# A change to a kernel

A Trainium2 kernel in raw Bass. Each change is traced through the code before it is run; then its result is given, and at the end why.

## The inputs

The reference program's inputs, by name, type and shape:

~~~text
x: float32 [1250, 512]
src: int32 [41250]
dst: int32 [41250]
edge_attr_8: float32 [41250, 8]
L0_gnn_ln_g: float32 [512]
L0_gnn_ln_b: float32 [512]
L0_gnn_Wq: float32 [512, 512]
L0_gnn_bq: float32 [512]
L0_gnn_Wk: float32 [512, 512]
L0_gnn_bk: float32 [512]
L0_gnn_Wv: float32 [512, 512]
L0_gnn_bv: float32 [512]
L0_gnn_W1: float32 [512, 512]
L0_gnn_b1: float32 [512]
L0_gnn_W2: float32 [512, 512]
L0_gnn_b2: float32 [512]
L0_mix_Wq: float32 [512, 512]
L0_mix_bq: float32 [512]
L0_mix_Wk: float32 [512, 512]
L0_mix_bk: float32 [512]
L0_mix_Wv: float32 [512, 512]
L0_mix_bv: float32 [512]
L0_mix_Wp: float32 [512, 512]
L0_mix_bp: float32 [512]
~~~

## The kernel

This version passes the check below. Parts that the changes do not touch are left out, as marked.

~~~python
import concourse.bass as bass
from concourse import mybir
from contextlib import ExitStack
F32 = mybir.dt.float32
BF16 = mybir.dt.bfloat16
I32 = mybir.dt.int32
U32 = mybir.dt.uint32
ALU = mybir.AluOpType
ACT = mybir.ActivationFunctionType
AX = mybir.AxisListType
N, D, H = 1250, 512, 8
HD = D // H
E = 41250
P = 125
NT = N // P
T = E // P
KC = D // 128
# ... lines 18 to 20 left out
ROW = 2 + H
G = 3
SG = 15
NG = T // G
NS = T // SG
# ... lines 26 to 28 left out
HV = HD + 1
BIG = 3.0e38
# ... lines 31 to 37 left out
class Count:
    def __init__(self, eng, sem):
        self.eng, self.sem, self.n, self.adds = eng, sem, 0, 0
    def inc(self, instruction):
        instruction.then_inc(self.sem, 1)
        self.n = self.n + 1
        self.adds += 1
    def link(self, instruction):
        self.inc(instruction)
        self.eng.wait_ge(self.sem, self.n)
# ... lines 48 to 69 left out
def past(s, n):
    return s >= n if isinstance(s, int) else True
def gps_layer(nc, x, src, dst, w_edge, ln_g, ln_b, Wq, bq, Wk, bk, Wv, bv, W1, b1, W2, b2,
              mWq, mbq, mWk, mbk, mWv, mbv, mWp, mbp, out, dbg=None):
    ctx = ExitStack()
    with ctx:
        ctx.enter_context(nc.allow_non_contiguous_dma(reason="columns of biases; rows of edges"))
        def sb(name, shape, dt=F32):
            return ctx.enter_context(nc.sbuf_tensor(name, shape, dt))
        def sem(name):
            return ctx.enter_context(nc.semaphore(name))
        def dram(name, shape):
            return nc.dram_tensor(name, shape, F32).ap()
        sorted_rows = dram("sorted_rows", [E, ROW])
        score_tab = dram("score_tab", [N * N, H])
        prob_tab = dram("prob_tab", [N * N, H])
        sorted_probs = dram("sorted_probs", [E, H + 1])
        XN = sb("XN", [P, NT, D])
        V1 = sb("V1", [P, NT, H, HV])
        W = [sb(f"W{i}", [128, KC, D]) for i in range(3)]
        KQ = sb("KQ", [128, 10000])
        XR = sb("XR", [128, 15600])
        ident = sb("ident", [128, 128])
# ... lines 93 to 98 left out
        bias_row = [sb(f"bias_row{i}", [P, D]) for i in range(3)]
        cols = sb("cols", [128, 6, KC])
        qbias = sb("qbias", [128, KC])
        minus1 = sb("minus1", [128, 1])
        eps_c = sb("eps_c", [128, 1])
# ... lines 104 to 109 stand in the diff
        relu_out = sb("relu_out", [P, 2 * G, 128], BF16)
        rank = [sb(f"rank{i}", [P, G]) for i in range(2)]
# ... lines 112 to 115 left out
        mv = sb("mv", [P, 2])
        rstd = sb("rstd", [P, 2])
        ta = [sb(f"ta{i}", [P, D]) for i in range(2)]
        tb = [sb(f"tb{i}", [128, KC, 128]) for i in range(2)]
        tc = sb("tc", [P, D])
        payr = [sb(f"payr{i}", [P, SG, ROW]) for i in range(2)]
# ... lines 122 to 127 stand in the diff
        QT = KQ[:, 5000:10000].rearrange("p (k n) -> p k n", k=KC)
        QM = KT
        hist = XR[0:CAT, 0:HI * T].rearrange("p (h t) -> p h t", h=HI)
        hist_flat = XR[0:LO, 0:HI * T]
        cum = XR[0:LO, 3640:3640 + HI * T + 1]
        baseA = XR[0:CAT, 8192:8192 + HI * T // 2].bitcast(BF16).rearrange("p (h t) -> p h t", h=HI)
        baseB = XR[0:CAT, 10010:10010 + HI * T // 2].bitcast(BF16).rearrange("p (h t) -> p h t", h=HI)
        qz = [XR[:, 11832 + 1000 * i:12832 + 1000 * i].rearrange("p (k b n) -> p k b n", k=KC, b=2) for i in range(2)]
        stage = [XR[0:P, 4096 * i:4096 * i + 4096] for i in range(2)]
        rows = XR[0:P, 0:T * ROW].rearrange("p (t c) -> p t c", c=ROW)
        Z0 = T * ROW
        zc = [XR[0:P, Z0 + 2640 * i:Z0 + 2640 * (i + 1)] for i in range(4)]
        score = zc[0].rearrange("p (t h) -> p t h", h=H)
        F0 = Z0 + 2640 * 4
        entry = XR[0:P, Z0 + 2640 * 2:Z0 + 2640 * 2 + T * (H + 1)].rearrange("p (t c) -> p t c", c=H + 1)
        flag = [XR[0:P, F0 + T * i:F0 + T * (i + 1)] for i in range(5)]
        halo = sb("halo", [P, 2, 2])
# ... lines 145 to 148 left out
        carry_in = sb("carry_in", [P, 4, H])
        cT = sb("cT", [H, 3, 128])
        PT = [KQ[0:P, 0:10000].rearrange("p (t o h) -> p t o h", t=NT, h=H),
              XR[0:P, 0:10000].rearrange("p (t o h) -> p t o h", t=NT, h=H)]
        def kq(i, shape):
            a = KQ[0:shape[0], 5000 + 520 * i:5000 + 520 * i + 512]
            return a
        km = KQ[0:P, 5000:5512]
        mt = KQ[0:P, 5520:6032]
        me = KQ[0:P, 6040:6552]
        vm = KQ[0:P, 6560:7080].rearrange("p (h c) -> p h c", h=H)
# ... lines 160 to 165 stand in the diff
            "edges_loaded", "weights_loaded", "x_loaded", "biases_loaded", "mix_weights_loaded",
            "proj_loaded", "w12_loaded", "mix_biases_loaded"))
# ... lines 168 to 170 left out
        s_d = sem("dve_chain")
# ... lines 172 to 185 left out
        s_bse = sem("base_gathered")
# ... lines 187 to 190 left out
        s_qk = sem("qkv_ready")
        s_qe = sem("q_evacuated")
        s_ve = sem("kv_evacuated")
# ... lines 194 to 197 left out
        s_st = [sem(f"score_stored{i}") for i in range(2)]
# ... lines 199 to 204 left out
        s_drain = [sem(f"drained{i}") for i in range(2)]
        s_soft = sem("probs_ready")
# ... lines 207 to 209 left out
        s_thr = sem("thresholds_ready")
        s_feedC = [sem(f"feedC{i}") for i in range(2)]
# ... lines 212 to 217 stand in the diff
        s_mexp = sem("mix_exp_ready")
        s_mk = sem("mix_kv_ready")
# ... lines 220 to 248 left out
        wv = lambda a: a.rearrange("(k p) n -> p k n", p=128)
        colv = lambda a: a.rearrange("(k p) -> p k", p=128)
        @block.sync
        def _(sp):
            for i, a in enumerate((src, dst)):
                sp.dma_start(XR[0:110, 4000 + 375 * i:4375 + 375 * i].bitcast(I32).rearrange("p (b q) -> p b q", b=3),
                             a.rearrange("(b r q) -> r b q", r=110, q=P)).then_inc(s_ldE, 16)
# ... lines 256 to 263 stand in the diff
                if past(g, 2):
                    sp.wait_ge(s_Adone[half], (g + (-half)) * (8 * SG))
                sp.dma_start(payr[half][:, :, 2:ROW], w_tiles[:, bass.ds(g * SG, SG), :]).then_inc(s_feed[half], 16)
                sp.wait_ge(s_pos, (g + 1) * (SG // G))
                sp.dma_start(payr[half][:, :, 0:2], od[:, bass.ds(g * SG, SG), :]).then_inc(s_feed[half], 16)
                sp.dma_start(idxr[half][:, :], pos[:, bass.ds(g * SG, SG)]).then_inc(s_feed[half], 16)
            steps(sp, NS, 2)(feed_a)
            for half in range(2):
                sp.wait_ge(s_Adone[half], 16 * SG * (NS // 2))
                sp.wait_ge(s_st[half], 16 * 15)
            sp.dma_start(rows, sorted_rows.rearrange("(p t) c -> p t c", t=T)).then_inc(s_rows, 16)
            sr = sorted_rows.rearrange("(p t) c -> p t c", t=T)
            sp.dma_start(halo[1:P, 0, :], sr[0:P - 1, T - 1, 0:2]).then_inc(s_rows, 16)
            sp.dma_start(halo[0:P - 1, 1, :], sr[1:P, 0, 0:2]).then_inc(s_rows, 16)
            sp.wait_ge(s_idxB, 1)
            idxB = flag[4].bitcast(U32)
            def drain(half, g):
                sp.dma_start(score[:, bass.ds(g * SG, SG), :],
                             payr[half][:, :, :].rearrange("p t c -> p (t c)")[:, 0:SG * H].rearrange("p (t h) -> p t h", h=H)).then_inc(s_drain[half], 16)
            def feed_b(g, half):
                if past(g, 2):
                    sp.wait_ge(s_Bdone[half], (g + (-half)) * (8 * SG))
                    drain(half, g + (-2))
                sp.dma_start(idxr[half][:, :], idxB[:, bass.ds(g * SG, SG)]).then_inc(s_feedB[half], 16)
            steps(sp, NS, 2)(feed_b)
            for half in range(2):
                sp.wait_ge(s_Bdone[half], 16 * SG * (NS // 2))
                drain(half, NS - 2 + half)
            sp.wait_ge(s_soft, 1)
            sp.dma_start(sorted_probs.rearrange("(p t) c -> p t c", t=T), entry).then_inc(s_ent, 16)
            sp.wait_ge(s_ent, 16)
            p_tiles = sorted_probs.rearrange("(t q) c -> q t c", q=P)
            def feed_c(g, half):
                if past(g, 2):
                    sp.wait_ge(s_Cdone[half], (g + (-half)) * (8 * SG))
                sp.dma_start(payr[half][:, :, 0:H + 1], p_tiles[:, bass.ds(g * SG, SG), :]).then_inc(s_feedC[half], 16)
            steps(sp, NS, 2)(feed_c)
            for half in range(2):
                sp.wait_ge(s_Cdone[half], 16 * SG * (NS // 2))
            sp.wait_ge(s_out, 16 * NT)
            sp.wait_ge(s_zero, 16 * ZD)
        @block.gpsimd
        def _(pool):
            pool.memset(ident[:, :], 0.0).then_inc(s_const, 1)
# ... lines 308 to 313 left out
            pool.memset(V1[:, :, :, HD:HV], 1.0).then_inc(s_const, 1)
            pool.memset(halo[:, :, :], -1.0).then_inc(s_const, 1)
# ... lines 316 to 335 left out
            def scatter_rows(g, half, done):
                for k in range(SG):
                    pool.indirect_dma_start(out=sorted_rows, out_offset=bass.IndirectOffsetOnAxis(ap=idxr[half][:, k:k + 1], axis=0),
                                            in_=payr[half][:, k, :], in_offset=None).then_inc(done, 16)
            stream(s_feed, 48, s_Adone, scatter_rows)
            for half in range(2):
                pool.wait_ge(s_st[half], 16 * 15)
            def gather_scores(g, half, done):
                wait_apart(s_drain[half], (g + (-half)) * 8 if past(g, 2) else None)
                ring = payr[half][:, :, :].rearrange("p t c -> p (t c)")
                for k in range(SG):
                    pool.indirect_dma_start(out=ring[:, k * H:(k + 1) * H], out_offset=None, in_=score_tab,
                                            in_offset=bass.IndirectOffsetOnAxis(ap=idxr[half][:, k:k + 1], axis=0)).then_inc(done, 16)
            stream(s_feedB, 16, s_Bdone, gather_scores)
            pool.wait_ge(s_zero, 16 * ZD)
            def insert_probs(g, half, done):
                for k in range(SG):
                    pool.indirect_dma_start(out=prob_tab, out_offset=bass.IndirectOffsetOnAxis(ap=payr[half][:, k, H:H + 1].bitcast(U32), axis=0),
                                            in_=payr[half][:, k, 0:H], in_offset=None,
                                            bounds_check=N * N - 1, oob_is_err=False).then_inc(done, 16)
            stream(s_feedC, 16, s_Cdone, insert_probs)
        @block.scalar
        def _(act):
            ch = Count(act, s_a)
            zt = prob_tab.rearrange("(p z) h -> p (z h)", p=P)
            def clear_table(i):
                act.dma_start(zt[:, bass.ds(i * (ZR * ZC), ZR * ZC)].rearrange("p (r z) -> p r z", z=ZC),
                              zero[:, :].unsqueeze(1).to_broadcast([P, ZR, ZC])).then_inc(s_zero, 16)
            def hist_evac(g, u):
                act.wait_ge(s_catH, g + 1)
                act.activation(hist[0:LO, :, bass.ds(g * G, G)].rearrange("p h t -> p t h"),
                               bank[u][0:LO, 0:G * HI].rearrange("p (t h) -> p t h", t=G), ACT.Copy).then_inc(s_hist, 1)
            steps(act, NG, 4, head=6)(hist_evac)
            act.wait_ge(s_const, 10)
            def ranks(g, half):
                act.wait_ge(s_eq, g + 1)
                if past(g, 2):
                    act.wait_ge(s_pos, g + (-1))
                for k in range(G):
                    act.activation(relu_out[:, half * G + k, 0:P], bank[2 + half][0:P, k * 128:k * 128 + P], ACT.Relu,
# ... lines 376 to 382 stand in the diff
                act.activation(rstd[:, r:r + 1], mv[:, 1:2], ACT.Sqrt, bias=eps_c[0:P, :]).then_inc(s_sq, 1)
            def qkv(t, half):
                more = not (isinstance(t, int) and t == NT - 1)
# ... lines 386 to 392 stand in the diff
                if more:
                    root(t + 1, 0)
# ... lines 395 to 401 stand in the diff
                for i in range(1, R1):
                    ranks(*g(i))
# ... lines 404 to 410 stand in the diff
            def scores(t, half):
                for c, (d0, dn) in enumerate(DC):
# ... lines 413 to 415 left out
                    if past(t, 1) or c == 2:
                        act.wait_ge(s_st[ring], (t + (-half)) * 24 + 16 * ((half * 3 + c) // 2))
# ... lines 418 to 422 left out
                            ranks(t * R2 + (R0 + NT * R1 + i), i % 2)
                    act.wait_ge(s_sa, s * 4 + 4)
# ... lines 425 to 430 stand in the diff
                act.wait_ge(s_xsT, t + 1)
# ... lines 432 to 437 stand in the diff
                act.activation(me, me, ACT.Exp).then_inc(s_mexp, 1)
# ... lines 439 to 447 stand in the diff
                    act.wait_ge(s_my, t)
                act.activation(tb[0][:, :, 0:P], bank[4][:, :].rearrange("p (k n) -> p k n", k=KC)[:, :, 0:P], ACT.Copy).then_inc(s_moe, 1)
            steps(act, NT, 2)(mix2)
            act.wait_ge(s_mye, NT)
            act.dma_start(bias_row[0][:, :], b2.partition_broadcast(P)).then_inc(s_ldb2, 16)
            act.wait_ge(s_zm, 1)
            act.activation(zc[2], zc[2], ACT.Exp).then_inc(s_ex, 1)
            pt = prob_tab.rearrange("(t p o) h -> p t (o h)", p=P, o=N)
            act.wait_ge(s_thr, 1)
            act.wait_ge(s_ent, 16)
            def load_probs(c, half):
                counts = [act.value_load(thr[0:1, bass.ds(c, 1), k:k + 1].rearrange("p a b -> p (a b)"), min_val=1, max_val=8 * SG * NS)
                          for k in range(2)]
                for k in range(2):
                    act.wait_ge(s_Cdone[k], counts[k])
                if past(c, 2):
                    act.wait_ge(s_pv, c + (-1))
                act.dma_start(PT[half].rearrange("p t o h -> p t (o h)"), pt[:, :, bass.ds(c * (P * H), P * H)]).then_inc(s_ptl[half], 16)
            def store(c):
# ... lines 467 to 473 stand in the diff
                act.dma_start(tc[:, :], x[bass.ds(c * P, P), :]).then_inc(s_xrl, 16)
                act.wait_ge(s_vT, c + 1)
                act.activation(tb[0][:, :, 0:P], bank[2][:, :].rearrange("p (k n) -> p k n", k=KC)[:, :, 0:P], ACT.Copy).then_inc(s_vTe, 1)
                act.wait_ge(s_y1, c + 1)
                for m in range(KC):
                    act.activation(tb[1][:, m, 0:P], bank[3][:, m * 128:m * 128 + P], ACT.Identity,
# ... lines 480 to 485 stand in the diff
        @block.tensor
        def _(pe):
            mm = nc.tensor.matmul
            pe.wait_ge(s_const, 13)
            pe.wait_ge(s_cast, 1)
            for a in range(2):
                for b in range(3):
                    last = nc.tensor.transpose(bank[a][0:P, b * 128:b * 128 + 110],
                                               KQ[0:110, 375 * (3 * 0 + a) + b * P:375 * a + (b + 1) * P], ident[0:110, 0:110])
            last.then_inc(s_edT, 1)
            def histogram(g, u):
                pe.wait_ge(s_cat, g + 1)
                if past(g, 4):
                    pe.wait_ge(s_hist, g + (-3))
                for k in range(G):
                    last = mm(bank[u][0:LO, k * HI:(k + 1) * HI], cat[u][:, k, 0:LO], cat[u][:, k, LO:CAT], start=True, stop=True)
                last.then_inc(s_catH, 1)
            steps(pe, NG, 4, head=6)(histogram)
            pe.wait_ge(s_tot, 1)
            mm(bank[6][0:LO, 0:HI], tri[:, :], small[:, 0, :], start=True, stop=False)
            mm(bank[6][0:LO, 0:HI], ones[:, :], small[:, 1, :], start=False, stop=True).then_inc(s_start, 1)
            pe.wait_ge(s_base, 1)
            def transpose_cat(g, u):
                tr = bank[u % 2][0:CAT, 0:G * 64].bitcast(BF16).rearrange("p (k n) -> p k n", k=G)
                pe.wait_ge(s_cat, NG + g + 1)
                if past(g, 2):
# ... lines 512 to 515 left out
            def ranking(g, u):
                half = u % 2
                pe.wait_ge(s_catT, g + 1)
                if past(g, 2):
                    pe.wait_ge(s_rank, g * 3 + (-3))
                    pe.wait_ge(s_pos, g + (-1))
                for k in range(G):
                    eq = bank[2 + half][0:P, k * 128:k * 128 + P]
                    mm(eq, catT[half][:, k, 0:P], catT[half][:, k, 0:P], start=True, stop=False)
                    last = mm(eq, identb[0:P, 0:P], negtri[:, 0:P], start=False, stop=True)
                last.then_inc(s_eq, 1)
                for k in range(G):
                    b = bank[half][0:P, 256 + k * HI:256 + (k + 1) * HI]
                    mm(b, catT[half][:, k, 0:P], baseA[:, :, bass.ds(g * G + k, 1)], start=True, stop=False)
                    last = mm(b, catT[half][:, k, 0:P], baseB[:, :, bass.ds(g * G + k, 1)], start=False, stop=True)
                last.then_inc(s_bse, 1)
                if not isinstance(g, int) or g + 1 < NG:
                    transpose_cat(g + 1, (u + 1) % 4)
# ... lines 534 to 540 stand in the diff
                pe.wait_ge(s_xh, t + 1)
                if past(t, 1):
                    pe.wait_ge(s_x2, t * 4)
                for k in range(KC):
                    last = nc.tensor.transpose(bank[4][:, k * 128:k * 128 + P], ta[half][:, k * 128:(k + 1) * 128], ident[0:P, 0:P])
                last.then_inc(s_xhT, 1)
                rank_next(0)
# ... lines 548 to 567 stand in the diff
                    s = t * 3 + c
                    for h in range(H):
                        if past(t, 1) or c > 0 or h >= 4:
                            pe.wait_ge((s_sa, s_sd)[h % 2], s * 4 + (h // 2 - 1))
                        mm(bank[4 + h % 4][0:P, 0:dn], qz[half][:, h // 2, h % 2, :], KT[:, h // 2, d0:d0 + dn],
                           start=True, stop=True).then_inc(s_sc, 1)
                        if h % 4 == 3:
                            i = 2 * c + h // 4
                            ranking(t * R2 + (R0 + NT * R1 + i), (R0 + NT * R1 + R2 * half + i) % 4)
# ... lines 577 to 582 stand in the diff
            def mix1(t, half):
                pe.wait_ge(s_xs, t + 1)
                if past(t, 1):
                    pe.wait_ge(s_xnT, t)
# ... lines 587 to 592 stand in the diff
                for m in range(KC):
                    for k in range(KC):
                        last = mm(bank[1][:, m * 128:m * 128 + P], W[0][:, k, m * 128:(m + 1) * 128], tb[half][:, k, 0:P],
                                  start=(k == 0), stop=(k == KC - 1))
                last.then_inc(s_mp, 1)
                for j in range(1, 3):
# ... lines 599 to 604 stand in the diff
                for k in range(KC):
                    last = mm(bank[4 + k // 2][:, (k % 2) * 2 * HV:(k % 2 + 1) * 2 * HV], km[:, k * 128:(k + 1) * 128],
# ... lines 607 to 610 left out
            pe.wait_ge(s_ldwp, 16)
            def mix2(t, half):
                pe.wait_ge(s_qms, t + 1)
                if past(t, 1):
                    pe.wait_ge(s_mon, t)
                for k in range(KC):
                    last = mm(bank[2 + k // 2][0:P, (k % 2) * 2 * HV:(k % 2 + 1) * 2 * HV], qt[:, k, 0:P], kv[:, k, :, :], start=True, stop=True)
                last.then_inc(s_mo, 1)
                pe.wait_ge(s_mon, t + 1)
                if past(t, 1):
                    pe.wait_ge(s_moe, t)
                for k in range(KC):
                    last = nc.tensor.transpose(bank[4][:, k * 128:k * 128 + P], ta[0][:, k * 128:(k + 1) * 128], ident[0:P, 0:P])
                last.then_inc(s_moT, 1)
                pe.wait_ge(s_moe, t + 1)
                if past(t, 1):
                    pe.wait_ge(s_mye, t)
                for k in range(KC):
                    last = mm(bank[5][0:P, :], tb[0][:, k, 0:P], W[2][:, k, :], start=(k == 0), stop=(k == KC - 1))
# ... lines 630 to 632 left out
            for r in range(3):
                pe.wait_ge(s_cin, r + 1)
                nc.tensor.transpose(bank[6][0:H, 0:P], carry_in[:, 0, :], ident[0:P, 0:P])
                nc.tensor.transpose(bank[6][0:H, 128:128 + P], carry_in[:, 1, :], ident[0:P, 0:P]).then_inc(s_cT, 1)
                pe.wait_ge(s_co, r + 1)
                nc.tensor.transpose(bank[7][0:P, 0:H], cT[:, 2, 0:P], ident[0:H, 0:H]).then_inc(s_cb, 1)
# ... lines 639 to 670 left out
        def _(dve):
# ... lines 672 to 690 left out
            def build_cat(g, half):
# ... lines 692 to 695 left out
                v.tensor_tensor(cat[half][:, :, LO:CAT], hi_b.to_broadcast([P, G, HI]),
                                iota[:, 0:HI].unsqueeze(1).to_broadcast([P, G, HI]), ALU.is_equal).then_inc(s_cat, 1)
# ... lines 698 to 702 left out
            dve.wait_ge(s_hist, NG)
# ... lines 704 to 708 left out
            v.tensor_tensor(small[:, 0, :], cum1[:, :, T - 1], small[:, 1, :], ALU.subtract).then_inc(s_tot, 1)
# ... lines 710 to 714 left out
            v.tensor_tensor(baseB[0:LO, :, :], hist[0:LO, :, :], baseA[0:LO, :, :], ALU.subtract).then_inc(s_base, 1)
            def evacuate_catT(g, u):
                dve.wait_ge(s_trp, g + 1)
                if past(g, 2):
                    dve.wait_ge(s_bse, g + (-1))
                tr = bank[u % 2][0:CAT, 0:G * 64].bitcast(BF16).rearrange("p (k n) -> p k n", k=G)
                v.tensor_copy(catT[u % 2][:, :, 0:P], tr[:, :, 0:P]).then_inc(s_catT, 1)
            def position(g, u):
                dve.wait_ge(s_bse, g + 1)
                ch.link(v.tensor_tensor(sel[:, :, :], bank[u % 2][0:P, 256:256 + G * HI].rearrange("p (k h) -> p k h", k=G),
                                        cat[u][:, :, LO:CAT], ALU.mult))
                ch.link(v.tensor_reduce(sel1[:, :], sel[:, :, :], AX.X, ALU.add))
                dve.wait_ge(s_rank, g * 3 + 3)
                v.tensor_tensor(pos[:, bass.ds(g * G, G)], sel1[:, :], rank[u % 2][:, :], ALU.add).then_inc(s_pos, 1)
            def positions(g, u, between=None):
                known = isinstance(g, int)
                if past(g, 1):
                    position(g + (-1), (u - 1) % 4)
                    dve.wait_ge(s_pos, g)
                if not known or g + 2 < NG:
# ... lines 735 to 737 left out
                if not known or g + 1 < NG:
# ... lines 739 to 744 left out
            def wait_apart(semaphore, value):
                dve.wait_ge(semaphore, value)
                ch.inc(v.memset(idle[0:1, 1:2], 0.0))
            def normalize(dst_ap, src_ap, var_n):
                wait_apart(s_d, ch.n)
                ch.inc(v.bn_stats(stat[:, :], src_ap))
                wait_apart(s_d, ch.n)
                v.bn_aggr(mv[:, :], stat[:, :]).then_inc(s_var, 1)
                return var_n
            def finish_norm(dst_ap, src_ap, r, sq_n):
                dve.wait_ge(s_sq, sq_n)
# ... lines 756 to 762 stand in the diff
            def norm_again(t):
                ch.link(finish_norm(tile(t), tile(t), 0, t * 2 + 1))
                normalize(None, tile(t), None)
            def norm_done(t, half):
# ... lines 767 to 772 stand in the diff
                def second():
                    if more:
                        norm_again(t + 1)
                def third():
# ... lines 777 to 783 stand in the diff
                    norm_first(t + 1)
                positions(*g(0))
# ... lines 786 to 794 stand in the diff
            steps(dve, NT, 2, tail=2, chains=(ch,))(qkv)
            dve.wait_ge(s_qe, 4 * NT)
            def stage_q(t, half):
                if past(t, 2):
                    dve.wait_ge(s_sc, t * 24 + (-24))
                v.tensor_copy(qz[half][0:64, :, 0, :], QT[0:64, :, bass.ds(t * P, P)])
                v.tensor_copy(qz[half][64:128, :, 1, :], QT[64:128, :, bass.ds(t * P, P)]).then_inc(s_qs, 1)
            def scores(t, half):
                for c, (d0, dn) in enumerate(DC):
# ... lines 804 to 806 left out
                    if past(t, 1) or c == 2:
                        dve.wait_ge(s_st[ring], (t + (-half)) * 24 + 16 * ((half * 3 + c) // 2))
# ... lines 809 to 815 left out
                    if c == 1 and not (isinstance(t, int) and t == NT - 1):
# ... lines 817 to 819 left out
            position(NG - 1, (NG - 1) % 4)
            idxB = flag[4].bitcast(U32)
# ... lines 822 to 829 stand in the diff
            ch.link(v.tensor_scalar(e0, bank[6][0:1, 0:NT], float((P * SG - 1) // 2), 1.0 / (P * SG), ALU.add, ALU.mult))
            ch.link(v.tensor_scalar(e0, e0, RNE, None, ALU.add))
            ch.link(v.tensor_scalar(e0, e0, RNE, None, ALU.subtract))
            ch.link(v.tensor_scalar(e1, e0, 0.5, -0.25, ALU.mult, ALU.add))
            ch.link(v.tensor_scalar(e1, e1, RNE, None, ALU.add))
            ch.link(v.tensor_scalar(e1, e1, RNE, None, ALU.subtract))
            ch.link(v.tensor_tensor(e2, e0, e1, ALU.subtract))
            ch.link(v.tensor_scalar(thr[:, :, 0], e2, 16.0 * SG, 1.0, ALU.mult, ALU.max))
            v.tensor_scalar(thr[:, :, 1], e1, 16.0 * SG, 1.0, ALU.mult, ALU.max).then_inc(s_thr, 1)
            dve.wait_ge(s_ldbm, 48)
            ch.link(v.memset(kv[:, :, :, :], 0.0))
            ch.link(v.memset(vm[:, :, HD:HV], 1.0))
# ... lines 842 to 848 stand in the diff
                for m in range(KC):
                    last = v.tensor_scalar(qe[:, m, 0:P], bank[1][:, m * 128:m * 128 + P], cols[:, 4, m:m + 1], 0.0, ALU.add, ALU.min)
                last.then_inc(s_mmin, 1)
                for m in range(KC):
                    last = v.tensor_scalar(qt[:, m, 0:P], bank[1][:, m * 128:m * 128 + P], cols[:, 4, m:m + 1], 0.0, ALU.add, ALU.max)
                ch.link(last)
                dve.wait_ge(s_mexp, t * 2 + 1)
                ch.link(v.tensor_tensor(QM[:, :, bass.ds(t * P, P)], qt[:, :, 0:P], qe[:, :, 0:P], ALU.add))
                dve.wait_ge(s_mp, t * 3 + 2)
                ch.link(v.tensor_tensor(mt, bank[2][0:P, :], bias_row[0][:, :], ALU.add))
                v.tensor_scalar(me, mt, 0.0, None, ALU.min).then_inc(s_mmin, 1)
                dve.wait_ge(s_mp, t * 3 + 3)
                ch.link(v.tensor_tensor(vm[:, :, 0:HD], bank[3][0:P, :].rearrange("p (h c) -> p h c", h=H),
# ... lines 862 to 867 stand in the diff
                    for a in range(2):
                        block_ = kv[64 * a:64 * a + 64, 2 * b:2 * b + 2, a, :]
# ... lines 870 to 873 left out
            def mix2(t, half):
                if past(t, 1):
                    dve.wait_ge(s_mo, t)
                v.tensor_copy(qt[:, :, 0:P], QM[:, :, bass.ds(t * P, P)]).then_inc(s_qms, 1)
                dve.wait_ge(s_mo, t + 1)
                for b in range(2):
                    ch.link(v.reciprocal(mrec[:, 4 * b:4 * b + 4], bank[2 + b][0:P, 0:4 * HV].rearrange("p (h c) -> p h c", h=4)[:, :, HD]))
                if past(t, 1):
                    dve.wait_ge(s_moT, t)
                for b in range(2):
                    last = v.tensor_tensor(ta[0][:, 256 * b:256 * b + 256].rearrange("p (h c) -> p h c", h=4),
                                           bank[2 + b][0:P, 0:4 * HV].rearrange("p (h c) -> p h c", h=4)[:, :, 0:HD],
                                           mrec[:, 4 * b:4 * b + 4].unsqueeze(2).to_broadcast([P, 4, HD]), ALU.mult)
                last.then_inc(s_mon, 1)
                xt = XN[:, bass.ds(t, 1), :].rearrange("p a d -> p (a d)")
                ch.link(v.tensor_tensor(xt, xt, bias_row[2][:, :], ALU.add))
# ... lines 890 to 904 stand in the diff
            ch.link(v.tensor_tensor(same_next[:, T - 1:T], oo[:, T - 1:T], halo[:, 1, 0:1], ALU.is_equal))
            ch.link(v.tensor_scalar(cut, same_prev, -1.0, BIG, ALU.add, ALU.mult))
# ... lines 907 to 912 stand in the diff
                dve.wait_ge(s_cT, r + 1)
                ch.link(v.tensor_copy(cT[:, 0, 0:P], bank[6][0:H, 0:P]))
                ch.link(v.tensor_copy(cT[:, 1, 0:P], bank[6][0:H, 128:128 + P]))
                ch.link(v.memset(cT[:, 2, :], first))
                if reverse:
                    ch.link(v.tensor_tensor_scan(cT[:, 2, 0:P - 1][:, ::-1], cT[:, 1, 1:P][:, ::-1], cT[:, 0, 1:P][:, ::-1], first, op0, op1))
                else:
                    ch.link(v.tensor_tensor_scan(cT[:, 2, 1:P], cT[:, 1, 0:P - 1], cT[:, 0, 0:P - 1], first, op0, op1))
# ... lines 921 to 932 stand in the diff
            ch.link(v.tensor_scalar(cut, same_next, -1.0, -1.0, ALU.add, ALU.mult))
            ch.link(v.tensor_tensor(fh, fh, cut.unsqueeze(1).to_broadcast([P, H, T]), ALU.mult))
            def back_scan(initial):
                for h in range(H):
# ... lines 937 to 944 stand in the diff
            ph = zc[2].rearrange("p (h t) -> p h t", h=H)
            sh = zc[1].rearrange("p (h t) -> p h t", h=H)
            def sum_scan(initial):
                for h in range(H):
# ... lines 949 to 963 stand in the diff
                dve.wait_ge(s_pv, c + 1)
                vb = lambda b: bank[b][0:P, 0:4 * HV].rearrange("p (h c) -> p h c", h=4)
                for b in range(2):
                    ch.link(v.tensor_scalar(den[:, 4 * b:4 * b + 4], vb(b)[:, :, HD], 1e-16, None, ALU.add))
                ch.link(v.reciprocal(den[:, :], den[:, :]))
                if past(c, 1):
                    dve.wait_ge(s_vT, c)
                for b in range(2):
                    last = v.tensor_tensor(ta[0][:, 256 * b:256 * b + 256].rearrange("p (h c) -> p h c", h=4), vb(b)[:, :, 0:HD],
                                           den[:, 4 * b:4 * b + 4].unsqueeze(2).to_broadcast([P, 4, HD]), ALU.mult)
                last.then_inc(s_vals, 1)
                xt = XN[:, bass.ds(c, 1), :].rearrange("p a d -> p (a d)")
                dve.wait_ge(s_xrl, c * 16 + 16)
                ch.link(v.tensor_tensor(xt, xt, tc[:, :], ALU.add))
                ch.link(v.tensor_tensor(xt, xt, bias_row[0][:, :], ALU.add))
# ... lines 979 to 981 left out
                if past(c, 1):
                    dve.wait_ge(s_out, c * 16)
                y = ta[1]
                ch.link(finish_norm(y[:, :], xt, 0, 2 * NT + 1 + c))
                ch.link(v.tensor_scalar(hot[:, :], y[:, 64:112], 0.5, None, ALU.is_gt))
                ch.link(v.tensor_tensor(hot[:, :], hot[:, :], down16[:, :], ALU.mult))
                ch.link(v.tensor_reduce(dig[:, 0:3], hot[:, :].rearrange("p (a b) -> p a b", b=16), AX.X, ALU.max))
                ch.link(v.tensor_scalar(dig[:, 3:6], dig[:, 0:3], 0.0, None, ALU.is_gt))
                ch.link(v.tensor_scalar(dig[:, 0:3], dig[:, 0:3], 16.0, -1.0, ALU.subtract, ALU.mult))
                ch.link(v.tensor_tensor(dig[:, 0:3], dig[:, 0:3], dig[:, 3:6], ALU.mult))
                ch.link(v.scalar_tensor_tensor(out=dig[:, 6:7], in0=dig[:, 1:2], scalar=16.0, in1=dig[:, 0:1], op0=ALU.mult, op1=ALU.add))
# ... lines 993 to 1044 left out
~~~

## The check

Each version is built for the chip and then run in the instruction-level simulator with its race detector on. The run must end, and the outputs must be finite and agree with the reference within bounds. A version can fail by a data race, a semaphore race, a deadlock, NaN or inf, wrong values, a read of memory that it has not written, or a refusal by the build. The simulator fills memory that was never written with NaN and refuses most reads of bytes that still belong to an earlier tile.

## Change 1, to the kernel above

~~~diff
--- before.py
+++ after.py
@@ -104,6 +104,7 @@
         od = sb("od", [P, T, 2])
         lo = sb("lo", [P, T])
         hi = sb("hi", [P, T])
+        lastp, place = lo[:, :], hi[:, :]
         pos = sb("pos", [P, T], U32)
         cat = [sb(f"cat{i}", [P, G, 128], BF16) for i in range(4)]
         catT = [sb(f"catT{i}", [CAT, G, 128], BF16) for i in range(2)]
@@ -122,6 +123,7 @@
         idxr = [sb(f"idxr{i}", [P, SG], U32) for i in range(2)]
         idle = sb("idle", [1, 2])
         zero = sb("zero", [P, ZC])
+        saved = sb("saved", [P, NT, 2])
         ends = sb("ends", [P, 4, NT])
         thr = sb("thr", [1, NT, 2], I32)
         KT = KQ[:, 0:5000].rearrange("p (k n) -> p k n", k=KC)
@@ -160,6 +162,9 @@
         qe = KQ[:, 7080:7592].rearrange("p (k n) -> p k n", k=KC)
         qt = KQ[:, 7600:8112].rearrange("p (k n) -> p k n", k=KC)
         kv = KQ[:, 8120:8120 + 8 * HV].rearrange("p (k b c) -> p k b c", k=KC, b=2)
+        xnv = KQ[:, 8660:9172].rearrange("p (k n) -> p k n", k=KC)
+        WV = XR[:, 5940:7988].rearrange("p (k n) -> p k n", k=KC)
+        bv_row = XR[0:P, 7988:8500]
         mrec = KQ[0:P, 8650:8658]
         bank = [ctx.enter_context(nc.psum_tensor(f"bank{i}", [128, 512], F32)) for i in range(8)]
         s_ldE, s_ldW, s_ldx, s_ldb, s_ldwm, s_ldwp, s_ldw12, s_ldbm = (sem(n) for n in (
@@ -212,6 +217,12 @@
         s_Cdone = [sem(f"inserted{i}") for i in range(2)]
         s_xs = sem("xn_staged")
         s_xsT = sem("xn_transposed")
+        s_xv = sem("normed_again")
+        s_xvT = sem("normed_again_transposed")
+        s_xvx = sem("v_input_ready")
+        s_v = sem("v_ready")
+        s_ve1 = sem("v_evacuated")
+        s_ldv = sem("v_weights_loaded")
         s_xnT = sem("xnT_ready")
         s_mp = sem("mix_projected")
         s_mmin = sem("mix_min_ready")
@@ -256,8 +267,7 @@
             sp.dma_start(XN[:, :, :], x.rearrange("(t p) d -> p t d", p=P)).then_inc(s_ldx, 16)
             for i, a in enumerate((ln_g, ln_b, bq, bk, mbq, b1)):
                 sp.dma_start(cols[:, i, :], colv(a)).then_inc(s_ldb, 16)
-            sp.dma_start(bias_row[0][:, :], bv.partition_broadcast(P)).then_inc(s_ldb, 16)
-            for i, a in enumerate((Wq, Wk, Wv)):
+            for i, a in enumerate((Wq, Wk)):
                 sp.dma_start(W[i][:, :, :], wv(a)).then_inc(s_ldW, 16)
             w_tiles = w_edge.rearrange("(t q) h -> q t h", q=P)
             def feed_a(g, half):
@@ -376,7 +386,7 @@
                                    bias=minus1[0:P, :], accum_out=rank[half][:, k:k + 1]).then_inc(s_rank, 1)
             for g in range(R0):
                 ranks(g, g % 2)
-            act.wait_ge(s_ldb, 16 * 7)
+            act.wait_ge(s_ldb, 16 * 6)
             ch.link(act.mul(qbias[:, :], cols[:, 2, :], SCALE))
             def root(t, r):
                 act.wait_ge(s_var, t * 2 + (r + 1))
@@ -386,7 +396,7 @@
                 g = lambda i: (t * R1 + (R0 + i), (R0 + i) % 2)
                 act.wait_ge(s_xhT, t + 1)
                 if past(t, 2):
-                    act.wait_ge(s_qk, t * 3 + (-3))
+                    act.wait_ge(s_qk, t * 2 + (-2))
                 for k in range(KC):
                     act.activation(tb[half][:, k, 0:P], bank[4][:, k * 128:k * 128 + P], ACT.Identity,
                                    bias=cols[:, 1, k:k + 1], scale=cols[:, 0, k:k + 1]).then_inc(s_x2, 1)
@@ -395,7 +405,7 @@
                 ranks(*g(0))
                 if more:
                     root(t + 1, 1)
-                act.wait_ge(s_qk, t * 3 + 1)
+                act.wait_ge(s_qk, t * 2 + 1)
                 for m in range(KC):
                     act.activation(QT[:, m, bass.ds(t * P, P)], bank[5][:, m * 128:m * 128 + P], ACT.Identity,
                                    bias=qbias[:, m:m + 1], scale=SCALE).then_inc(s_qe, 1)
@@ -404,7 +414,7 @@
             root(0, 0)
             root(0, 1)
             steps(act, NT, 2, tail=2, chains=(ch,))(qkv)
-            act.wait_ge(s_qk, 3 * NT)
+            act.wait_ge(s_qk, 2 * NT)
             for i, a in enumerate((mWq, mWk, mWv)):
                 act.dma_start(W[i][:, :, :], wv(a)).then_inc(s_ldwm, 16)
             st = score_tab.rearrange("(o d) h -> o (d h)", d=N)
@@ -425,6 +435,11 @@
                     act.wait_ge(s_sd, s * 4 + 4)
                     act.dma_start(st[bass.ds(t * P, P), d0 * H:(d0 + dn) * H], stage[ring][:, 0:dn * H]).then_inc(s_st[ring], 16)
             steps(act, NT, 2, tail=2)(scores)
+            for half in range(2):
+                act.wait_ge(s_st[half], 16 * 15)
+            act.wait_ge(s_bse, NG)
+            act.dma_start(WV, wv(Wv)).then_inc(s_ldv, 16)
+            act.dma_start(bv_row, bv.partition_broadcast(P)).then_inc(s_ldv, 16)
             for i, a in enumerate((mbk, mbv, mbp)):
                 act.dma_start(bias_row[i][:, :], a.partition_broadcast(P)).then_inc(s_ldbm, 16)
             def mix1(t, half):
@@ -432,6 +447,12 @@
                 if past(t, 2):
                     act.wait_ge(s_mp, t * 3 + (-3))
                 act.activation(tb[half][:, :, 0:P], bank[0][:, :].rearrange("p (k n) -> p k n", k=KC)[:, :, 0:P], ACT.Copy).then_inc(s_xnT, 1)
+                act.wait_ge(s_xvT, t + 1)
+                if past(t, 1):
+                    act.wait_ge(s_v, t)
+                for k in range(KC):
+                    act.activation(xnv[:, k, 0:P], bank[6][:, k * 128:k * 128 + P], ACT.Identity,
+                                   bias=cols[:, 1, k:k + 1], scale=cols[:, 0, k:k + 1]).then_inc(s_xvx, 1)
                 act.wait_ge(s_mmin, t * 2 + 1)
                 act.activation(qe[:, :, 0:P], qe[:, :, 0:P], ACT.Exp).then_inc(s_mexp, 1)
                 act.wait_ge(s_mmin, t * 2 + 2)
@@ -439,9 +460,9 @@
                 clear_table(t)
             steps(act, NT, 2)(mix1)
             act.wait_ge(s_mp, 3 * NT)
+            act.dma_start(W[2][:, :, :], wv(mWp)).then_inc(s_ldwp, 16)
             for i, a in enumerate((W1, W2)):
                 act.dma_start(W[i][:, :, :], wv(a)).then_inc(s_ldw12, 16)
-            act.dma_start(W[2][:, :, :], wv(mWp)).then_inc(s_ldwp, 16)
             def mix2(t, half):
                 act.wait_ge(s_moT, t + 1)
                 if past(t, 1):
@@ -467,7 +488,7 @@
                 act.wait_ge(s_fin, c + 1)
                 act.dma_start(out[bass.ds(c * P, P), :], ta[1][:, :]).then_inc(s_out, 16)
             def tail(c, half):
-                if not (isinstance(c, int) and c == NT - 1):
+                if not (isinstance(c, int) and c >= NT - 2):
                     load_probs(c + 1, 1 - half)
                 if past(c, 1):
                     store(c + (-1))
@@ -480,6 +501,8 @@
                                    bias=cols[:, 5, m:m + 1]).then_inc(s_y1e, 1)
                 act.wait_ge(s_var, 2 * NT + 1 + c)
                 act.activation(rstd[:, 0:1], mv[:, 1:2], ACT.Sqrt, bias=eps_c[0:P, :]).then_inc(s_sq, 1)
+                if isinstance(c, int) and c == NT - 2:
+                    load_probs(NT - 1, 1 - half)
             load_probs(0, 0)
             steps(act, NT, 2, tail=2)(tail)
             store(NT - 1)
@@ -534,7 +557,7 @@
             transpose_cat(0, 0)
             for g in range(R0):
                 ranking(g, g % 4)
-            pe.wait_ge(s_ldW, 48)
+            pe.wait_ge(s_ldW, 32)
             def qkv(t, half):
                 def rank_next(i):
                     ranking(t * R1 + (R0 + i), (R0 + i) % 4)
@@ -548,20 +571,17 @@
                 pe.wait_ge(s_x2, t * 4 + 4)
                 for j in range(2):
                     if past(t, 1):
-                        pe.wait_ge((s_qe, s_ve)[j], t * (4, 5)[j])
+                        pe.wait_ge((s_qe, s_ve)[j], t * 4)
                     for m in range(KC):
                         for k in range(KC):
                             last = mm(bank[5 + j][:, m * 128:m * 128 + P], W[j][:, k, m * 128:(m + 1) * 128], tb[half][:, k, 0:P],
                                       start=(k == 0), stop=(k == KC - 1))
                     last.then_inc(s_qk, 1)
                     rank_next(1 + j)
-                for k in range(KC):
-                    last = mm(bank[7][0:P, :], tb[half][:, k, 0:P], W[2][:, k, :], start=(k == 0), stop=(k == KC - 1))
-                last.then_inc(s_qk, 1)
                 rank_next(3)
             steps(pe, NT, 2, tail=2)(qkv)
             pe.wait_ge(s_qe, 4 * NT)
-            pe.wait_ge(s_ve, 5 * NT)
+            pe.wait_ge(s_ve, 4 * NT)
             def scores(t, half):
                 pe.wait_ge(s_qs, t + 1)
                 for c, (d0, dn) in enumerate(DC):
@@ -577,6 +597,7 @@
             steps(pe, NT, 2, tail=2)(scores)
             pe.wait_ge(s_cnt, 1)
             mm(bank[6][0:1, 0:NT], V1[:, 0, 0, HD:HV], ends[:, 0, :], start=True, stop=True).then_inc(s_end, 1)
+            pe.wait_ge(s_thr, 1)
             pe.wait_ge(s_ldwm, 48)
             pe.wait_ge(s_sa, 4 * 3 * NT)
             pe.wait_ge(s_sd, 4 * 3 * NT)
@@ -587,6 +608,12 @@
                 for k in range(KC):
                     last = nc.tensor.transpose(bank[0][:, k * 128:k * 128 + P], ta[half][:, k * 128:(k + 1) * 128], ident[0:P, 0:P])
                 last.then_inc(s_xsT, 1)
+                pe.wait_ge(s_xv, t + 1)
+                if past(t, 1):
+                    pe.wait_ge(s_xvx, t * 4)
+                for k in range(KC):
+                    last = nc.tensor.transpose(bank[6][:, k * 128:k * 128 + P], tc[:, k * 128:(k + 1) * 128], ident[0:P, 0:P])
+                last.then_inc(s_xvT, 1)
                 pe.wait_ge(s_xnT, t + 1)
                 if past(t, 1):
                     pe.wait_ge(s_mk, t)
@@ -599,6 +626,14 @@
                     for k in range(KC):
                         last = mm(bank[1 + j][0:P, :], tb[half][:, k, 0:P], W[j][:, k, :], start=(k == 0), stop=(k == KC - 1))
                     last.then_inc(s_mp, 1)
+                pe.wait_ge(s_xvx, t * 4 + 4)
+                if past(t, 1):
+                    pe.wait_ge(s_ve1, t)
+                else:
+                    pe.wait_ge(s_ldv, 32)
+                for k in range(KC):
+                    last = mm(bank[7][0:P, :], xnv[:, k, 0:P], WV[:, k, :], start=(k == 0), stop=(k == KC - 1))
+                last.then_inc(s_v, 1)
                 pe.wait_ge(s_mk, t + 1)
                 if past(t, 1):
                     pe.wait_ge(s_kva, t)
@@ -756,7 +791,7 @@
                 ch.link(v.reciprocal(rstd[:, r:r + 1], rstd[:, r:r + 1]))
                 return v.tensor_scalar(dst_ap, src_ap, mv[:, 0:1], rstd[:, r:r + 1], ALU.subtract, ALU.mult)
             dve.wait_ge(s_ldx, 16)
-            dve.wait_ge(s_ldb, 16 * 7)
+            dve.wait_ge(s_ldb, 16 * 6)
             tile = lambda t: XN[:, bass.ds(t, 1), :].rearrange("p a d -> p (a d)")
             def norm_first(t):
                 normalize(None, tile(t), None)
@@ -767,6 +802,8 @@
                 if past(t, 2):
                     dve.wait_ge(s_xhT, t + (-1))
                 finish_norm(ta[half][:, :], tile(t), 1, t * 2 + 2).then_inc(s_xh, 1)
+                ch.inc(v.tensor_copy(saved[:, bass.ds(t, 1), 0], mv[:, 0:1]))
+                ch.inc(v.tensor_copy(saved[:, bass.ds(t, 1), 1], rstd[:, 1:2]))
             def qkv(t, half):
                 more = not (isinstance(t, int) and t == NT - 1)
                 g = lambda i: (t * R1 + (R0 + i), (R0 + i) % 4)
@@ -777,7 +814,7 @@
                     if more:
                         norm_done(t + 1, 1 - half)
                 def k_out():
-                    dve.wait_ge(s_qk, t * 3 + 2)
+                    dve.wait_ge(s_qk, t * 2 + 2)
                     for m in range(KC):
                         v.tensor_scalar(KT[:, m, bass.ds(t * P, P)], bank[6][:, m * 128:m * 128 + P], cols[:, 3, m:m + 1], None, ALU.add).then_inc(s_ve, 1)
                 if more:
@@ -786,9 +823,6 @@
                 positions(*g(1), second)
                 positions(*g(2), third)
                 positions(*g(3), k_out)
-                dve.wait_ge(s_qk, t * 3 + 3)
-                v.tensor_tensor(V1[:, bass.ds(t, 1), :, 0:HD].rearrange("p a h c -> p (a h) c"), bank[7][0:P, :].rearrange("p (h c) -> p h c", h=H),
-                                bias_row[0][:, :].rearrange("p (h c) -> p h c", h=H), ALU.add).then_inc(s_ve, 1)
             norm_first(0)
             norm_again(0)
             norm_done(0, 0)
@@ -822,8 +856,8 @@
             dve.wait_ge(s_rows, 48)
             v.scalar_tensor_tensor(out=idxB, in0=rows[:, :, 0], scalar=float(N), in1=rows[:, :, 1], op0=ALU.mult, op1=ALU.add).then_inc(s_idxB, 1)
             for c in range(NT):
-                ch.link(v.tensor_scalar(zc[1][:, 0:T], rows[:, :, 0], float((c + 1) * P), None, ALU.is_lt))
-                ch.link(v.tensor_reduce(ends[:, 0, c:c + 1], zc[1][:, 0:T], AX.X, ALU.add))
+                ch.link(v.tensor_scalar(flag[0], rows[:, :, 0], float((c + 1) * P), None, ALU.is_lt))
+                ch.link(v.tensor_reduce(ends[:, 0, c:c + 1], flag[0], AX.X, ALU.add))
             v.memset(idle[0:1, 1:2], 0.0).then_inc(s_cnt, 1)
             dve.wait_ge(s_end, 1)
             e0, e1, e2 = ends[0:1, 1, :], ends[0:1, 2, :], ends[0:1, 3, :]
@@ -842,7 +876,10 @@
             def mix1(t, half):
                 if past(t, 2):
                     dve.wait_ge(s_xsT, t + (-1))
-                v.tensor_copy(ta[half][:, :], XN[:, bass.ds(t, 1), :].rearrange("p a d -> p (a d)")).then_inc(s_xs, 1)
+                v.tensor_copy(ta[half][:, :], tile(t)).then_inc(s_xs, 1)
+                if past(t, 1):
+                    dve.wait_ge(s_xvT, t)
+                v.tensor_scalar(tc[:, :], tile(t), saved[:, bass.ds(t, 1), 0], saved[:, bass.ds(t, 1), 1], ALU.subtract, ALU.mult).then_inc(s_xv, 1)
                 dve.wait_ge(s_mp, t * 3 + 1)
                 if past(t, 1):
                     dve.wait_ge(s_kv, t)
@@ -862,6 +899,9 @@
                                         bias_row[1][:, :].rearrange("p (h c) -> p h c", h=H), ALU.add))
                 dve.wait_ge(s_mexp, t * 2 + 2)
                 v.scalar_tensor_tensor(out=km, in0=mt, scalar=0.0, in1=me, op0=ALU.max, op1=ALU.add).then_inc(s_mk, 1)
+                dve.wait_ge(s_v, t + 1)
+                v.tensor_tensor(V1[:, bass.ds(t, 1), :, 0:HD].rearrange("p a h c -> p (a h) c"), bank[7][0:P, :].rearrange("p (h c) -> p h c", h=H),
+                                bv_row.rearrange("p (h c) -> p h c", h=H), ALU.add).then_inc(s_ve1, 1)
                 dve.wait_ge(s_kv, t + 1)
                 for b in range(2):
                     got = bank[4 + b][:, 0:4 * HV].rearrange("p (k b c) -> p k b c", k=2, b=2)
@@ -890,15 +930,12 @@
                 dve.wait_ge(s_my, t + 1)
                 v.tensor_tensor(xt, bank[5][0:P, :], xt, ALU.add).then_inc(s_mye, 1)
             steps(dve, NT, 2, chains=(ch,))(mix2)
-            for half in range(2):
-                dve.wait_ge(s_drain[half], 16 * (NS // 2))
             z, f, p, s = zc[1], zc[2], zc[2], zc[3]
             zh = zc[1].rearrange("p (h t) -> p h t", h=H)
             fh = zc[2].rearrange("p (h t) -> p h t", h=H)
             mh = zc[3].rearrange("p (h t) -> p h t", h=H)
             same_prev, cut, same_next, pair_prev = flag[0], flag[1], flag[2], flag[3]
             oo, dd = rows[:, :, 0], rows[:, :, 1]
-            ch.link(v.tensor_tensor(zh.rearrange("p h t -> p t h"), score, rows[:, :, 2:ROW], ALU.mult))
             ch.link(v.tensor_tensor(same_prev[:, 1:T], oo[:, 1:T], oo[:, 0:T - 1], ALU.is_equal))
             ch.link(v.tensor_tensor(same_prev[:, 0:1], oo[:, 0:1], halo[:, 0, 0:1], ALU.is_equal))
             ch.link(v.tensor_tensor(same_next[:, 0:T - 1], oo[:, 0:T - 1], oo[:, 1:T], ALU.is_equal))
@@ -907,6 +944,14 @@
             ch.link(v.tensor_tensor(pair_prev[:, 1:T], dd[:, 1:T], dd[:, 0:T - 1], ALU.is_equal))
             ch.link(v.tensor_tensor(pair_prev[:, 0:1], dd[:, 0:1], halo[:, 0, 1:2], ALU.is_equal))
             ch.link(v.tensor_tensor(pair_prev, pair_prev, same_prev, ALU.mult))
+            ch.link(v.tensor_reduce(carry_in[:, 3, 0:1], cut, AX.X, ALU.min))
+            ch.link(v.tensor_reduce(carry_in[:, 3, 1:2], same_next, AX.X, ALU.min))
+            ch.link(v.tensor_reduce(carry_in[:, 3, 2:3], pair_prev, AX.X, ALU.min))
+            ch.link(v.tensor_tensor(lastp[:, 0:T - 1], dd[:, 0:T - 1], dd[:, 1:T], ALU.is_equal))
+            ch.link(v.tensor_tensor(lastp[:, T - 1:T], dd[:, T - 1:T], halo[:, 1, 1:2], ALU.is_equal))
+            ch.link(v.tensor_tensor(lastp, lastp, same_next, ALU.mult))
+            ch.link(v.scalar_tensor_tensor(out=place, in0=dd, scalar=float(N), in1=oo, op0=ALU.mult, op1=ALU.add))
+            ch.link(v.scalar_tensor_tensor(out=place, in0=lastp, scalar=float(4 * N * N), in1=place, op0=ALU.mult, op1=ALU.add))
             def carries(r, last_cols, through, op0, op1, first, reverse):
                 ch.link(v.tensor_copy(carry_in[:, 0, :], last_cols))
                 v.tensor_copy(carry_in[:, 1, :], through.to_broadcast([P, H])).then_inc(s_cin, 1)
@@ -921,12 +966,21 @@
                 v.memset(rstd[0:1, 0:1], 0.0).then_inc(s_co, 1)
                 dve.wait_ge(s_cb, r + 1)
                 ch.link(v.tensor_copy(carry_in[:, 2, :], bank[7][0:P, 0:H]))
+            TP = (NS - 2) * SG
+            for half in range(2):
+                dve.wait_ge(s_drain[half], 16 * (NS // 2 - 1))
+            for a, b in ((0, TP), (TP, T)):
+                if a:
+                    for half in range(2):
+                        dve.wait_ge(s_drain[half], 16 * (NS // 2))
+                ch.link(v.tensor_tensor(zh.rearrange("p h t -> p t h")[:, a:b, :], score[:, a:b, :], rows[:, a:b, 2:ROW], ALU.mult))
+                for h in range(H):
+                    last = v.tensor_tensor_scan(fh[:, h, a:b], cut[:, a:b], zh[:, h, a:b], fh[:, h, a - 1:a] if a else -BIG, ALU.add, ALU.max)
+                ch.link(last)
             def max_scan(initial):
                 for h in range(H):
                     last = v.tensor_tensor_scan(fh[:, h, :], cut, zh[:, h, :], initial(h), ALU.add, ALU.max)
                 ch.link(last)
-            max_scan(lambda h: -BIG)
-            ch.link(v.tensor_reduce(carry_in[:, 3, 0:1], cut, AX.X, ALU.min))
             carries(0, fh[:, :, T - 1], carry_in[:, 3, 0:1], ALU.add, ALU.max, -BIG, False)
             max_scan(lambda h: carry_in[:, 2, h:h + 1])
             sn_b = same_next.unsqueeze(1).to_broadcast([P, H, T])
@@ -937,8 +991,7 @@
                     last = v.tensor_tensor_scan(mh[:, h, ::-1], same_next[:, ::-1], fh[:, h, ::-1], initial(h), ALU.mult, ALU.add)
                 ch.link(last)
             back_scan(lambda h: 0.0)
-            ch.link(v.tensor_reduce(carry_in[:, 3, 0:1], same_next, AX.X, ALU.min))
-            carries(1, mh[:, :, 0], carry_in[:, 3, 0:1], ALU.mult, ALU.add, 0.0, True)
+            carries(1, mh[:, :, 0], carry_in[:, 3, 1:2], ALU.mult, ALU.add, 0.0, True)
             back_scan(lambda h: carry_in[:, 2, h:h + 1])
             v.tensor_tensor(zc[2], zc[1], zc[3], ALU.subtract).then_inc(s_zm, 1)
             dve.wait_ge(s_ex, 1)
@@ -949,15 +1002,10 @@
                     last = v.tensor_tensor_scan(sh[:, h, :], pair_prev, ph[:, h, :], initial(h), ALU.mult, ALU.add)
                 ch.link(last)
             sum_scan(lambda h: 0.0)
-            ch.link(v.tensor_reduce(carry_in[:, 3, 0:1], pair_prev, AX.X, ALU.min))
-            carries(2, sh[:, :, T - 1], carry_in[:, 3, 0:1], ALU.mult, ALU.add, 0.0, False)
+            carries(2, sh[:, :, T - 1], carry_in[:, 3, 2:3], ALU.mult, ALU.add, 0.0, False)
             sum_scan(lambda h: carry_in[:, 2, h:h + 1])
             ch.link(v.tensor_copy(entry[:, :, 0:H], sh.rearrange("p h t -> p t h")))
-            ch.link(v.tensor_tensor(cut[:, 0:T - 1], dd[:, 0:T - 1], dd[:, 1:T], ALU.is_equal))
-            ch.link(v.tensor_tensor(cut[:, T - 1:T], dd[:, T - 1:T], halo[:, 1, 1:2], ALU.is_equal))
-            ch.link(v.tensor_tensor(cut, cut, same_next, ALU.mult))
-            ch.link(v.scalar_tensor_tensor(out=flag[0], in0=dd, scalar=float(N), in1=oo, op0=ALU.mult, op1=ALU.add))
-            v.scalar_tensor_tensor(out=entry[:, :, H].bitcast(U32), in0=cut, scalar=float(4 * N * N), in1=flag[0], op0=ALU.mult, op1=ALU.add).then_inc(s_soft, 1)
+            v.tensor_copy(entry[:, :, H].bitcast(U32), place).then_inc(s_soft, 1)
             dve.wait_ge(s_soft, 1)
             dve.wait_ge(s_ldb2, 16)
             def tail(c, half):
~~~

### Trace

1. The diff, in order.
- Names: `lastp, place` alias `lo, hi`; `saved` [P,10,2]; `xnv` KQ 8660:9172; `WV` XR 5940:7988; `bv_row` XR 7988:8500; six semaphores.
- SP: the `bv` and `Wv` loads go; `s_ldb` ends at 96, `s_ldW` at 32.
- ACT qkv: thresholds on `s_qk` become 2 per tile. After scores, ACT waits, then loads `WV` and `bv_row` on `s_ldv`. mix1 evacuates bank 6 into `xnv`. `W[2]` is loaded before W1 and W2. The last `load_probs` moves to the end of tail 8.
- PE: the bank 7 V product leaves qkv. mix1 gains transposes into bank 6 and a product into bank 7; a wait on `s_thr` is added.
- DVE: `saved` copies, V1 written in mix1, `flag[0]` as scratch for `ends`, flags computed early, first max scan split at TP, `place` prepared early.

2. Removed loads. Six column loads give `s_ldb` 96, matching `16 * 6` on ACT and DVE. `Wq` and `Wk` give 32, matching PE. `W[2]` is now first written by `mWv` under `s_ldwm`, and PE waits for 48. `bias_row[0]` is first written by `mbk`, and DVE waits for `s_ldbm` 48.

3. qkv counts. PE increments `s_qk` twice per tile, so Q of tile t is 2t+1 and K is 2t+2; ACT and DVE use those. ACT rewrites `tb[half]` at t=2 after `s_qk` 2, at t=5 after 8, and at t=9 after 16: in each case tile t-2 is finished. `s_ve` gets four per tile from `k_out`; PE waits t*4 and finally 40. `k_out` needs the K product, which PE issues before `rank_next(2)`, so no cycle appears.

4. Do the `saved` copies hold the right statistics? `norm_again(t)` rewrites XN by the first normalisation, then takes statistics of the result. `norm_done(t)` finishes with r=1 and copies `mv[:, 0:1]` and `rstd[:, 1:2]`. The next `bn_aggr` comes later on DVE. ACT can overwrite `rstd[:, 1:2]` only after a later `s_var`, whose DVE instruction follows the copies. XN is untouched until mix2, so mix1 rebuilds the old `ta` values exactly. The copies carry `ch.inc`, and later `ch.link` waits on larger `s_d` values cover their read. Each of `mv[:, 0:1]` and the two slices in the `tensor_scalar` is [P,1] fp32. A dynamic start on a pointer scalar is new; the Trainium skill does not say it is refused.

5. XR layout. T=330, ROW=10, so rows are 0:3300, zc0 3300:5940, zc1 5940:8580, zc2 8580:11220, zc3 11220:13860, and flags start at 13860. `WV` with `bv_row` fills 5940:8500, inside zc1 only. The old users are stage[1] (4096:8192) and baseA (from 8192). The waits `s_st[half]` at 240 cover 15 stores on each ring (30 in all), and `s_bse` NG covers every ranking product that reads baseA. SP's score drain writes only zc0. The `ends` scratch was zc1, which would race with `WV`; it now uses `flag[0]` at 13860:14190. qz[1] stops at 13832 and idxB starts at 15180, so this place is free.

6. `s_ldv` totals 32 from two DMAs, waited in full, as the Trainium skill's page "DMA: Bandwidth & Descriptors" requires. PE waits at t=0, assuming `steps` gives an integer first trip. DVE reads `bv_row` only after `s_v`, which follows that wait.

7. KQ. kv ends at 8640, mrec is 8650:8658, xnv is 8660:9172. QT's last readers are the `stage_q` copies; ACT reaches `xnv` through `s_xvT`, which depends on DVE's later `s_xv`. No overlap remains.

8. mix1 by hand.
- t=0: DVE writes ta[0] (`s_xs` 1), then tc (`s_xv` 1). PE transposes into bank 0, then bank 6 (`s_xvT` 1). ACT evacuates bank 0, then gives `s_xvx` 4. PE projects three times, waits `s_xvx` 4 and `s_ldv` 32, and gives `s_v` 1 before waiting `s_mk` 1. DVE gives `s_mk` 1, then waits `s_v` 1 and writes V1 (`s_ve1` 1).
- t=5: DVE waits `s_xvT` 5 before tc, ACT `s_v` 5 before xnv, PE `s_xvx` 20 before bank 6 and `s_ve1` 5 before bank 7. Every one belongs to tile 4.
- t=9: `s_xvx` reaches 40, `s_v` 10, `s_ve1` 10.

ACT's Exp of `qe` comes after `xnv`, but its wait on `s_v` t needs only the previous tile. PE never waits for that Exp before `s_v`. The circle does not close.

9. PSUM banks 6 and 7. The `s_end` product is in bank 6 and DVE reads it into e0; PE's new `s_thr` wait orders that before the first transpose. Score evacuations are covered by `s_sa` and `s_sd` at 120. Later carry transposes in banks 6 and 7 wait `s_cin`, signalled by DVE after its last V1 read of bank 7; PE itself waited `s_xvx` 40 for bank 6. That same `s_cin` also puts the last V1 write before PE's later value products.

10. V1 columns: DVE writes 0:HD, the ones stay in HD. The ones were already set under `s_const` and read by the `ends` product.

11. Split drains. NS=22, TP=300. DVE waits `s_drain[half]` 160 and reads tiles 0:300. Could the eleventh drain's increments fill in for the tenth? SP issues the eleventh only after `s_Bdone` 16*15*11, which needs the gather of g=20 or 21, and Pool precedes that with a wait of (g-half)*8 = 160. So all ten have finished. The eleventh writes score 300:330, disjoint from the read.

12. Split scan. Part one links its last scan. Part two multiplies 300:330, links, and scans from `fh[:, h, 299:300]`; max(cut + state, z) continues unchanged. `zh` overwrites WV after its last reader, since DVE had waited `s_v` 10.

13. Early flags. rows and halo come under `s_rows` 48. The three minima sit in columns 0, 1 and 2 of `carry_in[:, 3]`; `carries` writes rows 0 and 2 and row 1 only, so each survives. `cut` is later rewritten, after its minimum is taken. `place` peaks near 1.56M + 6.25M, below 2^24, so exact in fp32. `lo` and `hi` have had their last build_cat on DVE; some of those lines are left out. The copy into `entry` bitcast to U32 converts as the old output did.

14. W order: `s_ldwp` has one DMA and `s_ldw12` two; all come after `s_mp` 30, so no projection still reads W.

15. Tail. Dynamic trips load c+1 up to 8. At c=8 nothing is loaded at the start; the end loads 9 into half 1. c=9 loads nothing. Its `s_pv` wait is 8, covering tile 7 in PT[1]. Could PE ask for tile 9 before giving `s_vT` or `s_y1` of tile 8? ACT now waits for `s_y1` 9 and `s_var` 29 first. Such prefetch on PE would deadlock, but PE's tail is in left-out lines. DVE's printed tail handles value products and normalisation in tile order, and shows no early demand.

16. Space grows by 80 bytes per partition for `saved`; the total cannot be formed.

17. Weighing. No printed fault stands. The riskiest new access is `WV`/`bv_row` over stage and baseA, closed by `act.wait_ge(s_st[half], 16 * 15)` and `act.wait_ge(s_bse, NG)`. The residual risks are the moved last load against unseen PE order, and the dynamic pointer scalar. The forecast is a pass.

Verdict before the run: it passes the check (chance of passing: 80 in 100).

### Result

The version passed the check.

## Why change 1 passed

A near version failed with a data race:

~~~text
RaceCondition: Single-core race (core 0)
WRITE(XR) without proper synchronization with prior op WRITE(XR) that updates v_weights_loaded to 16, but this WRITE only waited on v_weights_loaded >= 0. The prior op is SDMA packets on HWDGE queue of Activation (qActDynamicHW) engines 0,1,2,3,4,5,6,7,8,9,10,11,12,13,14,15 (#33 on engine 0).
Prior Instruction I-1934 : ACT DMACopy wait:S[base_gathered]>=110 out=[dt.float32@XR_set+5940:[[15600, 128], [512, 4], [1, 512]]] in=[dt.float32@in_L0_gnn_Wv_dram_set:[[512, 128], [65536, 4], [1, 512]]] queue=qActDynamicHW mode=Copy oob_is_err=True cce_op=AluOpType.bypass single_packet=False ant_dge_precooked=True  update:S[v_weights_loaded]+=16
[cut]
~~~

From that version to this one:

~~~diff
--- before.py
+++ after.py
@@ -857,6 +857,6 @@
             v.scalar_tensor_tensor(out=idxB, in0=rows[:, :, 0], scalar=float(N), in1=rows[:, :, 1], op0=ALU.mult, op1=ALU.add).then_inc(s_idxB, 1)
             for c in range(NT):
-                ch.link(v.tensor_scalar(zc[1][:, 0:T], rows[:, :, 0], float((c + 1) * P), None, ALU.is_lt))
-                ch.link(v.tensor_reduce(ends[:, 0, c:c + 1], zc[1][:, 0:T], AX.X, ALU.add))
+                ch.link(v.tensor_scalar(flag[0], rows[:, :, 0], float((c + 1) * P), None, ALU.is_lt))
+                ch.link(v.tensor_reduce(ends[:, 0, c:c + 1], flag[0], AX.X, ALU.add))
             v.memset(idle[0:1, 1:2], 0.0).then_inc(s_cnt, 1)
             dve.wait_ge(s_end, 1)
~~~

The easiest place to break is the reuse of XR for the late V weights. With `Z0` = 3300, `zc[1]` covers columns 5940 to 8580, and `WV = XR[:, 5940:7988]` starts at the same column. The DMA into it waits on ACT for both `s_st` semaphores at 240 and `act.wait_ge(s_bse, NG)`. None of these waits mentions the DVE loop that fills `ends`, and that loop waits for `s_rows`, not for `s_ldv`.

In the near version the loop wrote `zc[1][:, 0:T]`, columns 5940 to 6270, inside `WV`. The message names I-1934, the copy of Wv to `XR_set+5940` after `base_gathered >= 110`, and a later write to XR that waited only for `v_weights_loaded >= 0`. The second instruction is cut off, but the two versions differ only in the loop's two lines, and of these only the `tensor_scalar` writes XR, so it is that write. Before the change no DMA wrote those columns until `load_probs` filled `PT[1]`, after `s_thr` and `s_ent`, so the same scratch met no load.

This version writes `flag[0]`, columns 13860 to 14190, above `qz[1]`, which ends at 13832, and below `idxB`, which begins at 15180. DVE next writes `zc[1]` only in the softmax part, after its wait for `s_v` at 10, and PE gave `s_v` only after `pe.wait_ge(s_ldv, 32)`.

The trace in hindsight. The forecast was right. Step 5 decided it: it placed `WV` inside zc1, said the old scratch there "would race with `WV`", and checked that 13860:14190 is free. The near run bears this out. Steps 11 and 12 close the split drain and the later reuse of `zc[1]` with the right counts, 160 and 10. No count or wait in the steps is false, but step 5's list of old users is incomplete: `cum` starts at column 3640 and is `HI * T + 1` wide, so it reaches into `WV` for any HI of 7 or more. The lines that set HI and use `cum` are left out, and the run shows no race there. Step 6 assumed an integer first trip from `steps`, step 13 rested partly on left-out `build_cat` lines, and step 15 on the left-out PE tail. The pass settles, for the build and the simulator, its open doubts: the pointer scalar with a dynamic start, the space, and the moved last `load_probs`. Behaviour on a chip was not run.

To carry over. When a load is moved to a later phase and placed in a region reused under several names, list every alias over those columns, including short scratch writes by other engines, and find a semaphore path from each to the DMA or from the DMA to each.
